# A change to a kernel

A Trainium2 kernel in raw Bass. Each change is traced through the code before it is run; then its result is given, and at the end why.

## The inputs

From the reference program:

~~~python
kernel_name = 'mk_seq_postln_d1_jaxref_r8_7f67aa'
~~~

The reference program's inputs, by name, type and shape:

~~~text
L0_attn_X: float32 [1, 1024, 256]
L0_attn_W_in: float32 [768, 256]
L0_attn_b_in: float32 [768]
L0_attn_W_out: float32 [256, 256]
L0_attn_b_out: float32 [256]
L0_ffn_gate_w: float32 [256, 8]
L0_ffn_fc1_w: float32 [8, 256, 256]
L0_ffn_fc1_b: float32 [8, 256]
L0_ffn_fc2_w: float32 [8, 256, 256]
L0_ffn_fc2_b: float32 [8, 256]
L0_ffn_alpha: float32 [8]
~~~

## The kernel

This version passes the check below. Parts that the changes do not touch are left out, as marked.

~~~python
from contextlib import ExitStack
import numpy as np
import concourse.bass as bass
from concourse import mybir
ALU = mybir.AluOpType
PE, DVE, SP = mybir.EngineType.PE, mybir.EngineType.DVE, mybir.EngineType.SP
BF16 = mybir.dt.bfloat16
I32 = mybir.dt.int32
ACT = mybir.ActivationFunctionType
AX_X = mybir.AxisListType.X
F32 = mybir.dt.float32
F32R = mybir.dt.float32r
P = 128
ROPE_THETA = 10000.0
LN_EPS = 1e-5
NORM_FLOOR = 1e-12
SLOT_TILES = 14
STEPS = 21
W1_SLOTS = 4
ROUTED = 7
DENSE_BEHIND = 2
POOL_DENSE = 3
GATHERED_FIRST = 5
OUT_LOW = 32
HOT_GROUPS = ((0, 8), (8, 14))
MASKED = -3.0e38
WARM_LOADS = 11
def layer_kernel(nc, x_tok, x_t, w_kv_t, w_q_t, w_out_t, b_rows, b_out, rope_tok, rope_t,
                 columns, tables, expert_w, fc2_b, out, x1_rows, pair_rows):
    _, T, D = x_tok.shape
    S = T * P
    KD = D // P
    E = expert_w.shape[0]
    ROT = 2 * rope_tok.shape[-1]
    HALF = rope_tok.shape[-1]
    NH = S // 512
    TPH = T // NH
    TS = SLOT_TILES
    RT = ROUTED
    FIRST_ROUTED = T - RT
    assert (D, KD, NH, E, T) == (256, 2, 2, 8, 8)
    with ExitStack() as ctx:
        def sb(name, shape, dt=F32):
            return ctx.enter_context(nc.sbuf_tensor(name, shape, dt))
        def sem(name):
            return ctx.enter_context(nc.semaphore(name))
        ps = ctx.enter_context(nc.psum_tensor("ps", [P, 8, 512], F32))
        early = sb("early", [P, 4 * S])
        xT = early[:, 0:KD * S].rearrange("p (k s) -> p k s", k=KD)
        wkv = sb("wkv", [P, KD, 2 * D])
# ... lines 51 to 67 left out
        def table(n):
            at[0] += n
            return tab[:, at[0] - n:at[0]]
# ... lines 71 to 91 left out
        qT = sb("qT", [P, S])
# ... lines 93 to 95 left out
        acc = sb("acc", [P, T, D])
# ... lines 97 to 99 left out
        stats = sb("stats", [P, T, 6])
        mv = sb("mv", [P, T, 2])
        sd = sb("sd", [P, T])
        table_unused = sb("table_unused", [P, 2])
        rstd = sb("rstd", [P, T])
        shift = sb("shift", [P, T])
        ident = sb("ident", [P, P])
# ... lines 107 to 111 left out
        which = sb("which", [P, 2, T])
# ... lines 113 to 123 left out
        base = sb("base", [P, E], BF16)
# ... lines 125 to 141 left out
        w_parts = sb("w_parts", [P, 3, 2 * RT], BF16)
        step_w = sb("step_w", [P, 3, STEPS, 2 * RT], BF16)
        scatter_i = sb("scatter_i", [P, TS], I32)
        gather_i = sb("gather_i", [P, TS], I32)
        choice_i = sb("choice_i", [P, TS], I32)
        first = sb("first", [P, TS])
        passed = sb("passed", [P, STEPS, E - 1])
        eps_s = sb("eps_s", [P, STEPS])
        w_off = sb("w_off", [P, STEPS], I32)
        e_no = sb("e_no", [P, STEPS], I32)
        b_off = sb("b_off", [P, STEPS], I32)
        y_off = sb("y_off", [P, STEPS], I32)
        step_at = sb("step_at", [P, STEPS])
# ... lines 155 to 157 left out
        g0 = sb("g0", [P, 2, KD, P])
        y0 = sb("y0", [P, 2, D])
        g = sb("g", [P, 2, KD, P])
        w1_now = rT[:].rearrange("p a (b k d) -> p (a b) k d", b=W1_SLOTS // 2, k=KD)
        x1T = early[:, 0:KD * S].rearrange("p (t k c) -> p t k c", t=T, k=KD)
        xs = early
        y_acc = kv[:].rearrange("p t d -> p (t d)")
        def g_flat(half_no):
            return (gT_hi, gT_lo)[half_no][:].bitcast(F32).rearrange("p k s -> p (k s)")
        def xg(i):
            return g_flat(i // 8)[:, (i % 8) * D:(i % 8 + 1) * D]
        def pair(t, k):
            return g_flat(t // 4)[:, (t % 4) * 2 * D + k * D:(t % 4) * 2 * D + (k + 1) * D]
        l_wq, l_wout, l_brow, l_rtok, l_rT, l_cols, l_b2, l_b2_all, l_x, l_bo = (
# ... lines 172 to 175 left out
        l_pair = [sem(f"l_pair{t}") for t in range(T)]
        stored, x1_stored, scattered = sem("stored"), sem("x1_stored"), sem("scattered")
# ... lines 178 to 182 left out
        q_mm, q_raw_ok, qab_ok, q_other_ok, q_rot_ok, q_sum1_ok, q_hi_ok, q_rot_lo0_ok, q_rot_lo1_ok, q_pass_lo_ok = (
            sem(n) for n in "q_mm q_raw_ok qab_ok q_other_ok q_rot_ok q_sum1_ok q_hi_ok q_rot_lo0_ok q_rot_lo1_ok q_pass_lo_ok".split())
# ... lines 185 to 188 left out
            sem(n) for n in "ident0 ident_ok const_ok all_ones_ok earlier_ok".split())
        lg_mm, route, gap_ok, th_ok, wt_ok, alp_sel_ok, alp_of_ok, chosen_ok, base_ok, pos_mm, keys_ok, tile_id_ok, hot_ok, inv_mm, idx_ok, scatter_ok, w_parts_ok, step_w_ok, w_mm, first_ok, w_off_ok, y_off_ok, w_side, b_off_ok, w_step_ok, e_no_ok = (
            sem(n) for n in "lg_mm route gap_ok th_ok wt_ok alp_sel_ok alp_of_ok chosen_ok base_ok pos_mm keys_ok tile_id_ok hot_ok inv_mm idx_ok scatter_ok w_parts_ok step_w_ok w_mm first_ok w_off_ok y_off_ok w_side b_off_ok w_step_ok e_no_ok".split())
        xs_mm, xs_ok, fc1_mm, g_ok, fc2_mm, acc0_ok, y_read, y_ok = (
            sem(n) for n in "xs_mm xs_ok fc1_mm g_ok fc2_mm acc0_ok y_read y_ok".split())
        w1_in = [sem(f"w1_in{i}") for i in range(W1_SLOTS)]
        x0T_ok, comb0_ok, comb0T_mm, comb0T_ok, d_fc1_mm, d_g_ok, d_fc2_mm, d_y_ok, d_sum_ok, d_add_ok, pool_sum_ok = (
            sem(n) for n in "x0T_ok comb0_ok comb0T_mm comb0T_ok d_fc1_mm d_g_ok d_fc2_mm d_y_ok d_sum_ok d_add_ok pool_sum_ok".split())
        sum2_ok, stats2_ok, mv2_ok, sd2_ok, rstd2_ok, shift2_ok, out_ok, out_dve_ok = (
            sem(n) for n in "sum2_ok stats2_ok mv2_ok sd2_ok rstd2_ok shift2_ok out_ok out_dve_ok".split())
        def raw(part):
            return part.bitcast(F32)
        def half(n):
            return slice(n * 512, (n + 1) * 512)
        def tile(t):
            return slice(t * P, (t + 1) * P)
        POOL_ROTATES = ((0, 2), (2, 4), (4, 6), (6, 8))
        def pairs(ap):
            return ap.rearrange("p t (c i) -> p t c i", c=2)
        def rotary_product(t0, t1, part, c):
            tiles = slice(t0, t1)
            return (pairs((rot_a, rot_b)[part][:, tiles, :])[:, :, c, :],
                    pairs(kv[:, tiles, 0:ROT])[:, :, c if part == 0 else 1 - c, :], rtok[:, part, tiles, :])
        def rotary_sum(t0, t1, c):
            tiles = slice(t0, t1)
            return (pairs(kv[:, tiles, 0:ROT])[:, :, c, :], pairs(rot_a[:, tiles, :])[:, :, c, :],
                    pairs(rot_b[:, tiles, :])[:, :, c, :])
        EVEN, ODD = slice(0, HALF), slice(HALF, ROT)
        Q_BANK = ((4, 5), (0, 1))
        X1T_BANK = (2, 3, 0, 2, 3, 0, 2, 3)
        LG_BANK, POS_BANK, INV_BANK = 1, 4, 1
        COMB_BANK = 2
        INV_AT, W_AT = 128, 256
        W_BANK = INV_BANK
        def x1T_before(t):
            return (t + 1) // 2, t // 2
        def loaded(engine, row, most, reason, s0=0, s1=STEPS):
            _, values = nc.values_load_multi_w_load_instructions(row[0:1, s0:s1], engines=[engine], min_val=0, max_val=most,
                                                                 skip_runtime_bounds_check_because=reason)
            return list(values)
        XS_BANK, H_BANK, Y_BANK = (0, 2), (3, 6), (5, 7)
        POOL_SUMS = (2, 4, 6)
        DENSE_AHEAD = E - DENSE_BEHIND
        def dense_expert(n):
            return n if n < DENSE_AHEAD else E + DENSE_AHEAD - n
        DENSE_LAST = (E - 1, E - 2)
        def two(bank, i):
            return ps[:, bank[i % 2], 0:D]
        block = ctx.enter_context(nc.Block())
        @block.sync
        def _(sp):
            def load_x_t(c):
                part = slice(c * 256, (c + 1) * 256)
                sp.dma_start(xT[:, :, part], x_t[:, :, part]).then_inc(l_xT[c], 16)
            sp.dma_start(wkv[:, 0, :], w_kv_t[:, 0, :]).then_inc(l_wkv[0], 16)
            load_x_t(0)
            sp.dma_start(wkv[:, 1, :], w_kv_t[:, 1, :]).then_inc(l_wkv[1], 16)
            load_x_t(1)
            sp.dma_start(bkv[:], b_rows.partition_broadcast(P)).then_inc(l_brow, 16)
            load_x_t(2)
            load_x_t(3)
            sp.dma_start(bo[:], b_out).then_inc(l_bo, 16)
            sp.dma_start(rtok[:], rope_tok).then_inc(l_rtok, 16)
            sp.dma_start(wq[:], w_q_t).then_inc(l_wq, 16)
            sp.dma_start(acc[:], x_tok).then_inc(l_x, 16)
            sp.dma_start(cols[:], columns).then_inc(l_cols, 16)
            sp.dma_start(rT[:], rope_t).then_inc(l_rT, 16)
            sp.dma_start(wout[:], w_out_t).then_inc(l_wout, 16)
            sp.dma_start(b2[:], fc2_b).then_inc(l_b2, 16)
            sp.dma_start(b2_all[:], fc2_b.rearrange("e d -> (e d)").partition_broadcast(P)).then_inc(l_b2_all, 16)
            sp.dma_start(tab[:], tables).then_inc(l_tab, 16)
            for e in range(E):
                sp.dma_start(wres[:, :, e, :], expert_w[e]).then_inc(l_exp, 16)
            for j in range(T // 2):
                if j < T // 2 - 1:
                    sp.wait_ge(x1_ok, 2 * j + 2)
                else:
                    sp.wait_ge(x1_last_ok, 2)
                sp.dma_start(x1_rows.rearrange("(p t) d -> p t d", t=T)[:, 2 * j:2 * j + 2, :],
                             x1[:, 2 * j:2 * j + 2, :]).then_inc(x1_stored, 16)
            sp.wait_ge(e_no_ok, 1)
            experts = loaded(SP, e_no, E - 1, "counts of E - 1 comparisons", 0, W1_SLOTS)
            for s in range(STEPS):
                if s == W1_SLOTS:
                    experts += loaded(SP, e_no, E - 1, "counts of E - 1 comparisons", W1_SLOTS, STEPS)
                if s >= W1_SLOTS:
                    sp.wait_ge(fc1_mm, s - W1_SLOTS + 1)
                sp.dma_start(w1_now[:, s % W1_SLOTS, :, :],
                             expert_w[bass.ds(experts[s], 1), :, 0:KD, :].rearrange("e p k d -> p (e k) d"))\
                  .then_inc(w1_in[s % W1_SLOTS], 16)
            sp.wait_ge(scattered, 16 * TS)
            for t in range(FIRST_ROUTED, T):
                sp.dma_start(g_flat(t // 4)[:, (t % 4) * 2 * D:(t % 4 + 1) * 2 * D],
                             pair_rows.rearrange("(p t k) d -> p (t k d)", t=T, k=2)
                             [:, t * 2 * D:(t + 1) * 2 * D]).then_inc(l_pair[t], 16)
            for j in range(T // 2):
                if j < T // 2 - 1:
                    sp.wait_ge(out_ok, 2 * j + 2)
                else:
                    sp.wait_ge(out_dve_ok, 2)
                sp.dma_start(out[2 * j * P:(2 * j + 2) * P, :].rearrange("(t p) d -> p t d", p=P),
                             z[:, 2 * j:2 * j + 2, :]).then_inc(stored, 16)
            sp.wait_ge(stored, 16 * (T // 2))
        @block.gpsimd
        def _(pool):
            g_ = nc.gpsimd
            g_.memset(raw(ones[:]), 1.0).then_inc(ones_ok, 1)
            g_.memset(ident[:], 0.0).then_inc(ident0, 1)
            g_.memset(eps[:], LN_EPS).then_inc(const_ok, 1)
            g_.memset(all_ones[:], 1.0).then_inc(all_ones_ok, 1)
            g_.memset(chosen[:, RT, :], 0.0).then_inc(all_ones_ok, 1)
            g_.iota(lane_key[:], pattern=[[1, P], [0, HOT_GROUPS[0][1]]], base=0, channel_multiplier=0,
                    allow_small_or_imprecise_dtypes=True).then_inc(keys_ok, 1)
            g_.iota(tile_key[:], pattern=[[P, TS], [0, 2 * RT]], base=0, channel_multiplier=0,
                    allow_small_or_imprecise_dtypes=True).then_inc(keys_ok, 1)
            g_.iota(step_key[:], pattern=[[1, STEPS], [0, 2 * RT]], base=-E, channel_multiplier=0,
                    allow_small_or_imprecise_dtypes=True).then_inc(keys_ok, 1)
            g_.iota(ids[:, 0, :], pattern=[[0, 2 * RT]], base=0, channel_multiplier=2 * T,
                    allow_small_or_imprecise_dtypes=True).then_inc(keys_ok, 1)
            g_.iota(ids[:, 1, :].rearrange("p (k t) -> p k t", k=2), pattern=[[1, 2], [2, RT]], base=2 * FIRST_ROUTED,
                    channel_multiplier=0, allow_small_or_imprecise_dtypes=True).then_inc(keys_ok, 1)
            g_.iota(step_at[:], pattern=[[D, STEPS]], base=0, channel_multiplier=0,
                    allow_small_or_imprecise_dtypes=True).then_inc(keys_ok, 1)
            pool.wait_ge(all_ones_ok, 1)
            g_.affine_select(out=earlier[:], in_=all_ones[:], compare_op=ALU.is_gt, fill=0.0, base=0,
                            pattern=[[1, P]], channel_multiplier=-1).then_inc(earlier_ok, 1)
            pool.wait_ge(ident0, 1)
            g_.affine_select(out=ident[:], in_=ident[:], compare_op=ALU.not_equal, fill=1.0, base=0,
                            pattern=[[-1, P]], channel_multiplier=1).then_inc(ident_ok, 1)
            pool.wait_ge(l_bo, 16)
            g_.tensor_copy(bo_parts[:], bo[:]).then_inc(bo_hi_ok, 1)
# ... lines 320 to 336 left out
            pool.wait_ge(q_raw_ok, 1)
            g_.tensor_tensor(qb[EVEN, 1, :], qT[ODD, half(1)], rT[ODD, 1, half(1)], ALU.mult).then_inc(q_other_ok, 1)
            pool.wait_ge(q_other_ok, 1)
            pool.wait_ge(qab_ok, 5)
            g_.tensor_tensor(qT[:, half(1)], qa[:, 1, :], qb[:, 1, :], ALU.add).then_inc(q_sum1_ok, 1)
            pool.wait_ge(q_hi_ok, 4)
            g_.tensor_tensor(gT_lo[:, 0, half(1)], qT[:, half(1)], raw(gT_hi[:, 0, half(1)]),
                            ALU.subtract).then_inc(q_rot_lo1_ok, 1)
            def gather(i):
                g_.indirect_dma_start(out=xg(i), out_offset=None, in_=x1_rows[:, :],
                                      in_offset=bass.IndirectOffsetOnAxis(ap=gather_i[:, i:i + 1], axis=0))\
                  .then_inc(x_in[i], 16)
            def scatter(i):
                pool.wait_ge(y_ok, i + E)
                g_.indirect_dma_start(out=pair_rows[:, :],
                                      out_offset=bass.IndirectOffsetOnAxis(ap=scatter_i[:, i:i + 1], axis=0),
                                      in_=y_acc[:, i * D:(i + 1) * D], in_offset=None)\
                  .then_inc(scattered, 16)
            def dense_add(n):
                pool.wait_ge(d_y_ok, n + 1)
                if n >= 1:
                    pool.wait_ge(d_sum_ok, n)
                g_.tensor_tensor(acc[:, 0, :], x1[:, 0, :] if n == 0 else acc[:, 0, :], y0[:, n % 2, :],
                                 ALU.add).then_inc(d_sum_ok, 1)
            sides = [0]
            def w_side_of(ins):
                sides[0] += 1
                ins.then_inc(w_side, 1)
                pool.wait_ge(w_side, sides[0])
            routed = slice(FIRST_ROUTED, T)
            pool.wait_ge(l_cols, 16)
            pool.wait_ge(chosen_ok, 1)
            g_.tensor_tensor(alp_sel[:].rearrange("p (k t) e -> p k t e", k=2), sel[:, :, routed, :],
                             alp.unsqueeze(1).unsqueeze(1).to_broadcast([P, 2, RT, E]), ALU.mult).then_inc(alp_sel_ok, 1)
            pool.wait_ge(wt_ok, 1)
            pool.wait_ge(alp_of_ok, 1)
            w_side_of(g_.tensor_tensor(w_of[:].rearrange("p (k t) -> p k t", k=2), wt[:, :, routed],
# ... lines 374 to 382 left out
            pool.wait_ge(x1_stored, 16 * (T // 2))
            pool.wait_ge(idx_ok, 1)
            for i in range(TS):
                if i >= GATHERED_FIRST:
                    pool.wait_ge(xs_ok, i - GATHERED_FIRST + 1)
                gather(i)
                if i == 1:
                    dense_add(2)
            pool.wait_ge(scatter_ok, 1)
            for i in range(TS):
                scatter(i)
            for t in POOL_SUMS:
                pool.wait_ge(l_pair[t], 16)
                g_.tensor_tensor(acc[:, t, :], pair(t, 0), pair(t, 1), ALU.add).then_inc(pool_sum_ok, 1)
        @block.scalar
        def _(act):
            a = nc.scalar
            def x_high(c):
                part = slice(c * 256, (c + 1) * 256)
                act.wait_ge(l_xT[c], 16)
                a.copy(fT_hi[:, :, part], xT[:, :, part]).then_inc(xT_hi_ok, 1)
            for k in range(KD):
                act.wait_ge(l_wkv[k], 16)
                a.copy(wkv_hi[:, k, :], wkv[:, k, :]).then_inc(wkv_hi_ok, 1)
                x_high(k)
            x_high(2)
# ... lines 409 to 411 left out
            def k_square(t):
                act.wait_ge(kv_ok, t + 1)
                a.activation(gT_lo[:, t // TPH, (t % TPH) * D:(t % TPH + 1) * D], kv[:, t, 0:D], ACT.Square,
                             accum_out=ksq[:, t:t + 1]).then_inc(ksq_ok, 1)
            def k_norm(n):
                act.wait_ge(ksq_ok, (n + 1) * TPH)
                q4 = slice(n * TPH, (n + 1) * TPH)
                a.activation(knorm[:, q4], ksq[:, q4], ACT.Sqrt).then_inc(knorm_ok, 1)
            def v_scaled(t):
                act.wait_ge(krec_ok, t // TPH + 1)
                a.activation(z[:, t, :], kv[:, t, D:2 * D], ACT.Copy, scale=krec[:, t:t + 1]).then_inc(vs_ok, 1)
            for t in range(TPH):
                k_square(t)
# ... lines 425 to 435 left out
            def q_raw():
                act.wait_ge(q_mm, 3)
                a.activation(qT[:, half(1)], ps[:, Q_BANK[1][0], :], ACT.Identity,
                             bias=bq[:, 0:1]).then_inc(q_raw_ok, 1)
            def q_pass(n):
                act.wait_ge(q_mm, 2 * n + 2)
                a.activation(gT_hi[:, 1, half(n)], ps[:, Q_BANK[n][1], :], ACT.Identity,
                             bias=bq[:, 1:2]).then_inc(q_hi_ok, 1)
            def q_rot_high(n):
                act.wait_ge((q_rot_ok, q_sum1_ok)[n], 1)
                a.copy(gT_hi[:, 0, half(n)], qT[:, half(n)]).then_inc(q_hi_ok, 1)
# ... lines 447 to 457 left out
            def root(j):
                act.wait_ge(mv_ok, 2 * j + 2)
                a.activation(sd[:, 2 * j:2 * j + 2], mv[:, 2 * j:2 * j + 2, 1], ACT.Sqrt,
                             bias=eps[:]).then_inc(sd_ok, 1)
            def x1_across(t):
                act.wait_ge(x1T_mm, t + 1)
                a.copy(x1T[:, t, :, :], ps[:, X1T_BANK[t], 0:D].rearrange("p (k c) -> p k c", k=KD))\
                 .then_inc(x1T_ok, 1)
            act.wait_ge(const_ok, 1)
            def normalise(j, src, dst, shifts, done):
                act.wait_ge(shifts, j + 1)
                for t in (2 * j, 2 * j + 1):
                    a.activation(dst[:, t, :], src[:, t, :], ACT.Identity, scale=rstd[:, t:t + 1],
                                 bias=shift[:, t:t + 1]).then_inc(done, 1)
# ... lines 472 to 484 left out
            def dense_gelu(e):
                act.wait_ge(d_fc1_mm, e + 1 if e < DENSE_AHEAD else DENSE_AHEAD + 1 + DENSE_LAST.index(e))
                if e >= 2:
                    act.wait_ge(d_fc2_mm, e - 1 if e < DENSE_AHEAD else DENSE_AHEAD + 1)
                for m in range(KD):
                    a.activation(g0[:, e % 2, m, :], two(H_BANK, e)[:, tile(m)], ACT.Gelu,
                                 bias=b1[:, e, m:m + 1]).then_inc(d_g_ok, 1)
            def dense_out(n):
                act.wait_ge(d_fc2_mm, n + 1)
                if n >= 2:
                    act.wait_ge(d_sum_ok, n - 1)
                e = dense_expert(n)
                a.activation(y0[:, n % 2, :], two(Y_BANK, n), ACT.Copy, scale=comb0[:, e:e + 1]).then_inc(d_y_ok, 1)
            def gelu(s):
                act.wait_ge(fc1_mm, s + 1)
                if s >= 2:
                    act.wait_ge(fc2_mm, s - 1)
                for m in range(KD):
                    a.activation(g[:, s % 2, m, :], two(H_BANK, s)[:, tile(m)], ACT.Gelu,
                                 bias=b1_flat[:, m:m + KD * (E - 1) + 1][:, bass.ds(b1_at[s], 1)]).then_inc(g_ok, 1)
            def residual(i):
                act.wait_ge(x_in[i], 16)
                a.activation(y_acc[:, i * D:(i + 1) * D], xg(i), ACT.Copy, scale=first[:, i:i + 1]).then_inc(acc0_ok, 1)
            dense_gelu(0)
            dense_gelu(1)
            act.wait_ge(gap_ok, 1)
            a.activation(th[:], gap[:], ACT.Tanh, scale=0.5).then_inc(th_ok, 1)
            act.wait_ge(comb0_ok, 1)
            dense_out(0)
            act.wait_ge(comb0T_mm, 1)
            a.copy(comb0T[:], ps[0:E, COMB_BANK, 0:P]).then_inc(comb0T_ok, 1)
            for e in range(2, DENSE_AHEAD):
                dense_gelu(e)
# ... lines 518 to 524 left out
                gelu(s)
                if s + 1 < TS:
                    residual(s + 1)
            for e in DENSE_LAST:
                dense_gelu(e)
            a.activation(table_unused[:, 1:2], eps[:], ACT.Sqrt)
            def root2(j):
                act.wait_ge(mv2_ok, 2 * j + 2)
                a.activation(sd[:, 2 * j:2 * j + 2], mv[:, 2 * j:2 * j + 2, 1], ACT.Sqrt,
                             bias=eps[:]).then_inc(sd2_ok, 1)
            def normalise2(j):
                act.wait_ge(shift2_ok, j + 1)
                for t in (2 * j, 2 * j + 1):
                    a.activation(z[:, t, :], acc[:, t, :], ACT.Identity, scale=rstd[:, t:t + 1],
                                 bias=shift[:, t:t + 1]).then_inc(out_ok, 1)
            root2(0)
            root2(1)
            normalise2(0)
            root2(2)
            normalise2(1)
# ... lines 545 to 547 left out
        def _(dve):
            v = nc.vector
            def kv_low(k):
                dve.wait_ge(wkv_hi_ok, k + 1)
                v.tensor_tensor(wkv_lo[:, k, :], wkv[:, k, :], raw(wkv_hi[:, k, :]),
                                ALU.subtract).then_inc(wkv_lo_ok, 1)
            def x_low(c):
                part = slice(c * 256, (c + 1) * 256)
                dve.wait_ge(xT_hi_ok, c + 1)
                v.tensor_tensor(fT_lo[:, :, part], xT[:, :, part], raw(fT_hi[:, :, part]),
                                ALU.subtract).then_inc(xT_lo_ok, 1)
            def kv_out(t):
                dve.wait_ge(kv_mm, t + 1)
                v.tensor_tensor(kv[:, t, :], ps[:, t % 4, :], bkv[:], ALU.add).then_inc(kv_ok, 1)
            def k_reciprocal(n):
                q4 = slice(n * TPH, (n + 1) * TPH)
                dve.wait_ge(knorm_ok, n + 1)
                v.tensor_scalar(kfloor[:, q4], knorm[:, q4], NORM_FLOOR, None, ALU.max).then_inc(kfloor_ok, 1)
                dve.wait_ge(kfloor_ok, n + 1)
                v.reciprocal(krec[:, q4], kfloor[:, q4]).then_inc(krec_ok, 1)
# ... lines 568 to 585 left out
            def q_turn(n, to, fr):
                v.scalar_tensor_tensor(out=qb[to, n, :], in0=ps[fr, Q_BANK[n][0], :], scalar=bq[fr, 0:1],
                                       in1=rT[fr, 1, half(n)], op0=ALU.add, op1=ALU.mult).then_inc(qab_ok, 1)
            def q_straight(n):
                v.scalar_tensor_tensor(out=qa[:, n, :], in0=ps[:, Q_BANK[n][0], :], scalar=bq[:, 0:1],
                                       in1=rT[:, 0, half(n)], op0=ALU.add, op1=ALU.mult).then_inc(qab_ok, 1)
            def q_pass_low(n):
                dve.wait_ge(q_hi_ok, (1, 3)[n])
                v.scalar_tensor_tensor(out=gT_lo[:, 1, half(n)], in0=ps[:, Q_BANK[n][1], :], scalar=bq[:, 1:2],
                                       in1=raw(gT_hi[:, 1, half(n)]), op0=ALU.add,
                                       op1=ALU.subtract).then_inc(q_pass_lo_ok, 1)
            def q_rotate():
                dve.wait_ge(qab_ok, 3)
                v.tensor_tensor(qT[:, half(0)], qa[:, 0, :], qb[:, 0, :], ALU.add).then_inc(q_rot_ok, 1)
# ... lines 600 to 625 left out
            def first_sum(j):
                for t in (2 * j, 2 * j + 1):
                    dve.wait_ge(o_mm, t + 1)
                    v.scalar_tensor_tensor(out=z[:, t, :], in0=acc[:, t, :], scalar=2.0, in1=ps[:, 4 + t % 4, 0:D],
                                           op0=ALU.mult, op1=ALU.add).then_inc(z_ok, 1)
            def first_stats(j):
                for t in (2 * j, 2 * j + 1):
                    dve.wait_ge(z_ok, t + 1)
                    v.bn_stats(stats[:, t, :], z[:, t, :]).then_inc(stats_ok, 1)
                for t in (2 * j, 2 * j + 1):
                    dve.wait_ge(stats_ok, t + 1)
                    v.bn_aggr(mv[:, t, :], stats[:, t, :]).then_inc(mv_ok, 1)
            def norm_scales(j, roots, recs, done):
                two = slice(2 * j, 2 * j + 2)
                dve.wait_ge(roots, j + 1)
                v.reciprocal(rstd[:, two], sd[:, two]).then_inc(recs, 1)
                dve.wait_ge(recs, j + 1)
                v.scalar_tensor_tensor(out=shift[:, two], in0=mv[:, two, 0], scalar=-1.0, in1=rstd[:, two],
                                       op0=ALU.mult, op1=ALU.mult).then_inc(done, 1)
            def x1_across(t):
                dve.wait_ge(x1T_mm, t + 1)
                v.tensor_copy(x1T[:, t, :, :], ps[:, X1T_BANK[t], 0:D].rearrange("p (k c) -> p k c", k=KD))\
                 .then_inc(x1T_odd_ok, 1)
# ... lines 649 to 662 left out
            def normalise_last(src, dst, roots, recs, done):
                dve.wait_ge(roots, T // 2)
                v.reciprocal(rstd[:, T - 2:T], sd[:, T - 2:T]).then_inc(recs, 1)
                dve.wait_ge(recs, T // 2)
                for t in (T - 2, T - 1):
                    v.tensor_scalar(dst[:, t, :], src[:, t, :], mv[:, t, 0:1], rstd[:, t:t + 1],
                                    ALU.subtract, ALU.mult).then_inc(done, 1)
# ... lines 670 to 673 left out
            def step(ins):
                steps[0] += 1
                ins.then_inc(route, 1)
                dve.wait_ge(route, steps[0])
            def per_tile(ap):
                return ap.unsqueeze(2).to_broadcast([P, T, E])
# ... lines 680 to 685 left out
            def largest(k, src):
                step(v.reduce_max(top[:, k, :], src, axis=AX_X))
                if k == 1:
                    v.tensor_tensor(gap[:], top[:, 0, :], top[:, 1, :], ALU.subtract).then_inc(gap_ok, 1)
                step(v.tensor_tensor(hit[:], src, per_tile(top[:, k, :]), ALU.is_equal))
                step(v.tensor_tensor(hit[:], hit[:], order_b, ALU.mult))
                step(v.reduce_max(which[:, k, :], hit[:], axis=AX_X))
                step(v.tensor_tensor(sel[:, k, :, :], order_b, per_tile(which[:, k, :]), ALU.is_equal))
# ... lines 694 to 729 left out
            v.tensor_tensor(tile_id[:], tile_hot[:].unsqueeze(1).to_broadcast([P, 2, TS, 2 * RT]),
                            ids[:].unsqueeze(2).to_broadcast([P, 2, TS, 2 * RT]), ALU.mult).then_inc(tile_id_ok, 1)
            for hot, (i0, i1) in zip(lane_hot, HOT_GROUPS):
                n = i1 - i0
                v.tensor_tensor(hot[:], lane_key[:, :, 0:n], lane_of[:, i0:i1].unsqueeze(1).to_broadcast([P, P, n]),
                                ALU.is_equal).then_inc(hot_ok, 1)
            step(v.scalar_tensor_tensor(out=step_of[:].rearrange("p (k t) -> p k t", k=2),
                                        in0=tile_of[:].rearrange("p (k t) -> p k t", k=2), scalar=1.0 / P,
# ... lines 738 to 743 left out
            dve.wait_ge(scatter_ok, 1)
            v.tensor_scalar(gather_i[:], scatter_i[:], 1, None, ALU.logical_shift_right).then_inc(idx_ok, 1)
            dve.wait_ge(w_parts_ok, 1)
            v.tensor_tensor(step_w[:], step_hot[:].unsqueeze(1).to_broadcast([P, 3, STEPS, 2 * RT]),
                            w_parts[:].unsqueeze(2).to_broadcast([P, 3, STEPS, 2 * RT]), ALU.mult).then_inc(step_w_ok, 1)
            v.tensor_scalar(w_off[:], eps_s[:], float(D), None, ALU.mult).then_inc(w_off_ok, 1)
            v.tensor_scalar(b_off[:], eps_s[:], float(KD), None, ALU.mult).then_inc(b_off_ok, 1)
            v.scalar_tensor_tensor(out=y_off[:], in0=eps_s[:], scalar=float(-D), in1=step_at[:],
                                   op0=ALU.mult, op1=ALU.add).then_inc(y_off_ok, 1)
            step(v.tensor_scalar(choice_i[:], scatter_i[:], 1, None, ALU.bitwise_and))
            v.tensor_scalar(first[:], choice_i[:], -1.0, 1.0, ALU.mult, ALU.add).then_inc(first_ok, 1)
            def x_evict(i):
                dve.wait_ge(xs_mm, i + 1)
                v.tensor_copy(xs[:, i * D:(i + 1) * D], two(XS_BANK, i)).then_inc(xs_ok, 1)
            def dense_add(n):
                dve.wait_ge(d_fc2_mm, n + 1)
                if n == POOL_DENSE:
                    dve.wait_ge(d_sum_ok, POOL_DENSE)
                else:
                    dve.wait_ge(d_add_ok, n - POOL_DENSE)
                e = dense_expert(n)
                if n == DENSE_AHEAD:
                    add = v.tensor_tensor(acc[:, 0, :], acc[:, 0, :], two(Y_BANK, n), ALU.add)
                else:
                    add = v.scalar_tensor_tensor(out=acc[:, 0, :], in0=two(Y_BANK, n), scalar=comb0[:, e:e + 1],
                                                 in1=acc[:, 0, :], op0=ALU.mult, op1=ALU.add)
                add.then_inc(d_add_ok, 1)
            dense_add(POOL_DENSE)
            dve.wait_ge(y_off_ok, 1)
# ... lines 773 to 784 left out
            def y_add(s):
                dve.wait_ge(fc2_mm, s + 1)
                at_expert = nc.s_assert_within(s * D - offs[s], 0, (E - 1) * D,
                                               skip_runtime_bounds_check_because="a step's expert is the step less its tile")
                v.tensor_tensor(y_plus[:, s % 2, :], two(Y_BANK, s), b2_all[:, bass.ds(at_expert, D)],
                                ALU.add).then_inc(y_read, 1)
                dve.wait_ge(y_read, s + 1)
                dve.wait_ge(acc0_ok, min(s + 1, TS))
                if s >= 1:
                    dve.wait_ge(y_ok, s)
                part = y_acc[:, bass.ds(offs[s], D)]
                v.scalar_tensor_tensor(out=part, in0=y_plus[:, s % 2, :], scalar=w_step[:, s:s + 1], in1=part,
                                       op0=ALU.mult, op1=ALU.add).then_inc(y_ok, 1)
            for s in range(STEPS + 1):
                if 3 <= s + 2 < TS:
                    x_evict(s + 2)
                if s >= 1:
                    y_add(s - 1)
            def last_sum(t):
                dve.wait_ge(l_pair[t], 16)
                v.tensor_tensor(acc[:, t, :], pair(t, 0), pair(t, 1), ALU.add).then_inc(sum2_ok, 1)
            def last_stats(j):
                for t in (2 * j, 2 * j + 1):
                    if t == 0:
                        dve.wait_ge(d_add_ok, E + 1 - POOL_DENSE)
                    elif t in POOL_SUMS:
                        dve.wait_ge(pool_sum_ok, POOL_SUMS.index(t) + 1)
                    else:
                        dve.wait_ge(sum2_ok, j + 1)
                    v.bn_stats(stats[:, t, :], acc[:, t, :]).then_inc(stats2_ok, 1)
                for t in (2 * j, 2 * j + 1):
                    dve.wait_ge(stats2_ok, t + 1)
                    v.bn_aggr(mv[:, t, :], stats[:, t, :]).then_inc(mv2_ok, 1)
            dense_add(DENSE_AHEAD + 1)
            dense_add(DENSE_AHEAD + 2)
            last_sum(1)
            last_stats(0)
            last_sum(3)
            norm_scales(0, sd2_ok, rstd2_ok, shift2_ok)
            last_stats(1)
            last_sum(5)
            norm_scales(1, sd2_ok, rstd2_ok, shift2_ok)
            last_stats(2)
            last_sum(7)
            norm_scales(2, sd2_ok, rstd2_ok, shift2_ok)
            last_stats(3)
            dve.wait_ge(sd2_ok, T // 2)
            v.reciprocal(rstd[:, T - 2:T], sd[:, T - 2:T]).then_inc(rstd2_ok, 1)
            dve.wait_ge(rstd2_ok, T // 2)
            for t in (T - 2, T - 1):
                v.tensor_scalar(z[:, t, :], acc[:, t, :], mv[:, t, 0:1], rstd[:, t:t + 1],
                                ALU.subtract, ALU.mult).then_inc(out_dve_ok, 1)
        @block.tensor
        def _(pe):
            def product(dst, terms, opened=False):
                for k, (lh, ll, rh, rl) in enumerate(terms):
                    nc.tensor.matmul(dst, lh, rh, start=k == 0 and not opened, stop=False)
                    nc.tensor.matmul(dst, lh, rl, start=False, stop=False)
                    last = nc.tensor.matmul(dst, ll, rh, start=False, stop=k == len(terms) - 1)
                return last
            def stay_warm(n, bank=1, at=0):
                for _ in range(n):
                    nc.tensor.matmul(ps[:, bank, at:at + P], raw(ones[:]), raw(ones[:]), start=True, stop=True)
# ... lines 848 to 861 left out
            def q_block(n, m):
                bank = Q_BANK[n][m]
                if bank < 4:
                    pe.wait_ge(kv_ok, 4 + bank + 1)
                product(ps[:, bank, :], [(wq_hi[:, k, tile(m)], wq_lo[:, k, tile(m)],
                                          fT_hi[:, k, half(n)], fT_lo[:, k, half(n)]) for k in range(KD)])\
                    .then_inc(q_mm, 1)
            def feature_sum(t):
                pe.wait_ge(vs_ok, t + 1)
                pe.wait_ge(rot_ok, t // 2 + 1)
                for k in range(KD):
                    last = nc.tensor.matmul(ps[:, 2 + k, 0:P], kv[:, t, tile(k)], z[:, t, tile(k)],
                                            start=t == 0, stop=t == T - 1)
                return last
# ... lines 876 to 897 left out
            def gate(t):
                even, odd = x1T_before(t + 1)
                if t % 2:
                    pe.wait_ge(x1T_odd_ok, odd)
                else:
                    pe.wait_ge(x1T_ok, even)
                for k in range(KD):
                    last = nc.tensor.matmul(ps[:, LG_BANK, t * E:(t + 1) * E], x1T[:, t, k, :], gw[:, k, :],
                                            start=k == 0, stop=k == KD - 1)
                last.then_inc(lg_mm, 1)
            def out_bias(t):
                nc.tensor.matmul(ps[:, 4 + t % 4, 0:D], ones[0:OUT_LOW + 1, :], bo_parts[:], start=True, stop=False)
# ... lines 910 to 945 left out
            def dense_fc1(e):
                if 2 <= e < DENSE_AHEAD:
                    pe.wait_ge(d_g_ok, 2 * e - 2)
                for m in range(KD):
                    for k in range(KD):
                        last = nc.tensor.matmul(two(H_BANK, e)[:, tile(m)], wres[:, k, e, tile(m)], x0T[:, k, :],
                                                start=k == 0, stop=k == KD - 1)
                last.then_inc(d_fc1_mm, 1)
            def dense_fc2(n):
                if 2 <= n < POOL_DENSE + 2:
                    pe.wait_ge(d_y_ok, n - 1)
                elif POOL_DENSE + 2 <= n <= DENSE_AHEAD:
                    pe.wait_ge(d_add_ok, n - POOL_DENSE - 1)
                if n == DENSE_AHEAD:
                    pe.wait_ge(comb0T_ok, 1)
                    nc.tensor.matmul(two(Y_BANK, n), comb0T[:], b2[:], start=True, stop=True).then_inc(d_fc2_mm, 1)
                    return
                e = dense_expert(n)
                pe.wait_ge(d_g_ok, 2 * e + 2 if e < DENSE_AHEAD else 2 * (DENSE_AHEAD + 1 + DENSE_LAST.index(e)))
                for k in range(KD):
                    last = nc.tensor.matmul(two(Y_BANK, n), g0[:, e % 2, k, :], wres[:, KD + k, e, :],
                                            start=k == 0, stop=k == KD - 1)
                last.then_inc(d_fc2_mm, 1)
            flat = chosen[:].rearrange("p t e -> p (t e)")
            def places():
                pe.wait_ge(earlier_ok, 1)
                pe.wait_ge(all_ones_ok, 2)
                pe.wait_ge(z_ok, T)
                pe.wait_ge(chosen_ok, 1)
                nc.tensor.matmul(ps[:, POS_BANK, 0:(RT + 1) * E], earlier[:], flat, start=True, stop=False)
                for back in range(1, RT):
                    nc.tensor.matmul(ps[:, POS_BANK, back * E:RT * E], all_ones[:], flat[:, 0:(RT - back) * E],
                                     start=False, stop=False)
                pe.wait_ge(base_ok, 1)
                nc.tensor.matmul(ps[:, POS_BANK, 0:(RT + 1) * E].rearrange("p (t e) -> p t e", e=E), all_ones[:],
                                 base[:].unsqueeze(1).to_broadcast([P, RT + 1, E]), start=False, stop=True).then_inc(pos_mm, 1)
            def pair_lane(i):
                group = 0 if i < HOT_GROUPS[0][1] else 1
                return lane_hot[group][:, :, i - HOT_GROUPS[group][0]]
            def inverted(group):
                pe.wait_ge(tile_id_ok, 1)
                pe.wait_ge(hot_ok, group + 1)
                for i in range(*HOT_GROUPS[group]):
                    last = nc.tensor.matmul(ps[:, INV_BANK, INV_AT:INV_AT + 2 * TS], pair_lane(i),
                                            tile_id[:, :, :, i].rearrange("p c j -> p (c j)"),
                                            start=i == 0, stop=i == 2 * RT - 1)
                return last
            def step_weights():
                pe.wait_ge(step_w_ok, 1)
                for i in range(2 * RT):
                    last = nc.tensor.matmul(ps[:, W_BANK, W_AT:W_AT + 3 * STEPS], pair_lane(i),
                                            step_w[:, :, :, i].rearrange("p c s -> p (c s)"),
                                            start=i == 0, stop=i == 2 * RT - 1)
                last.then_inc(w_mm, 1)
# ... lines 1000 to 1022 left out
            def x_across(i):
                pe.wait_ge(x_in[i], 16)
                if i >= 2:
                    pe.wait_ge(xs_ok, i - 1)
                for k in range(KD):
                    last = nc.tensor.transpose(two(XS_BANK, i)[:, tile(k)], xg(i)[:, tile(k)], ident[:])
                last.then_inc(xs_mm, 1)
            def weights(blk, s):
                return wres[:, blk, :, :].rearrange("p e d -> p (e d)")[:, bass.ds(e_off[s], D)]
# ... lines 1032 to 1046 left out
            def fc2(s):
                pe.wait_ge(g_ok, 2 * s + 2)
                if s >= 2:
                    pe.wait_ge(y_read, s - 1)
                else:
                    pe.wait_ge(d_add_ok, DENSE_AHEAD + 1 - POOL_DENSE)
                for k in range(KD):
                    last = nc.tensor.matmul(two(Y_BANK, s), g[:, s % 2, k, :], weights(KD + k, s),
                                            start=k == 0, stop=k == KD - 1)
                last.then_inc(fc2_mm, 1)
            pe.wait_ge(comb0T_ok, 1)
            x_across(0)
            x_across(1)
# ... lines 1060 to 1065 left out
                    pe.wait_ge(g_ok, 2 * STEPS - 2)
                    dense_fc1(DENSE_LAST[0])
                if s + 2 < TS:
                    x_across(s + 2)
                if s >= 1:
                    fc2(s - 1)
            dense_fc1(DENSE_LAST[1])
            pe.wait_ge(y_read, STEPS - 1)
            dense_fc2(DENSE_AHEAD + 1)
            pe.wait_ge(y_read, STEPS)
            dense_fc2(DENSE_AHEAD + 2)
def kernel(**inputs):
    import concourse.bacc as bacc
    from concourse.bass_utils import run_bass_kernel_spmd
    a = {k.replace("L0_", ""): np.asarray(v) for k, v in inputs.items()}
    x = a["attn_X"][0]
    S, D = x.shape
    T, KD, ROT = S // P, D // P, D // 2
    def blocks(m):
        return m.reshape(-1, P, m.shape[-1]).transpose(1, 0, 2)
# ... lines 1086 to 1097 left out
    E = a["ffn_gate_w"].shape[1]
# ... lines 1099 to 1109 left out
    def everywhere(row):
        return np.broadcast_to(np.asarray(row, dtype=np.float32).reshape(-1), (P, np.size(row)))
# ... lines 1112 to 1132 left out
    for name, value in arrays.items():
        value = np.ascontiguousarray(value)
        send[f"in_{name}"] = value
        args.append(nc.dram_tensor(f"in_{name}", value.shape, F32, kind="ExternalInput").ap())
    out = nc.dram_tensor("out", (S, D), F32, kind="ExternalOutput")
    scratch = [nc.dram_tensor(name, shape, F32, kind="Internal").ap()
# ... lines 1139 to 1143 left out
~~~

## The check

Each version is built for the chip and then run in the instruction-level simulator with its race detector on. The run must end, and the outputs must be finite and agree with the reference within bounds. A version can fail by a data race, a semaphore race, a deadlock, NaN or inf, wrong values, a read of memory that it has not written, or a refusal by the build. The simulator fills memory that was never written with NaN and refuses most reads of bytes that still belong to an earlier tile.

## Change 1, to the kernel above

~~~diff
--- before.py
+++ after.py
@@ -20,6 +20,7 @@
 ROUTED = 7
 DENSE_BEHIND = 2
 POOL_DENSE = 3
+HELD = SLOT_TILES - 1
 GATHERED_FIRST = 5
 OUT_LOW = 32
 HOT_GROUPS = ((0, 8), (8, 14))
@@ -145,6 +146,8 @@
         gather_i = sb("gather_i", [P, TS], I32)
         choice_i = sb("choice_i", [P, TS], I32)
         first = sb("first", [P, TS])
+        held_row = sb("held_row", [P, 1])
+        zeros = sb("zeros", [P, 2 * D])
         passed = sb("passed", [P, STEPS, E - 1])
         eps_s = sb("eps_s", [P, STEPS])
         w_off = sb("w_off", [P, STEPS], I32)
@@ -161,6 +164,8 @@
         w1_now = rT[:].rearrange("p a (b k d) -> p (a b) k d", b=W1_SLOTS // 2, k=KD)
         x1T = early[:, 0:KD * S].rearrange("p (t k c) -> p t k c", t=T, k=KD)
         xs = early
+        token_row = qT[:, 0:RT * P]
+        held_hot = wkv[:].rearrange("p k d -> p (k d)")[:, 0:RT * P]
         y_acc = kv[:].rearrange("p t d -> p (t d)")
         def g_flat(half_no):
             return (gT_hi, gT_lo)[half_no][:].bitcast(F32).rearrange("p k s -> p (k s)")
@@ -192,10 +197,10 @@
         xs_mm, xs_ok, fc1_mm, g_ok, fc2_mm, acc0_ok, y_read, y_ok = (
             sem(n) for n in "xs_mm xs_ok fc1_mm g_ok fc2_mm acc0_ok y_read y_ok".split())
         w1_in = [sem(f"w1_in{i}") for i in range(W1_SLOTS)]
-        x0T_ok, comb0_ok, comb0T_mm, comb0T_ok, d_fc1_mm, d_g_ok, d_fc2_mm, d_y_ok, d_sum_ok, d_add_ok, pool_sum_ok = (
-            sem(n) for n in "x0T_ok comb0_ok comb0T_mm comb0T_ok d_fc1_mm d_g_ok d_fc2_mm d_y_ok d_sum_ok d_add_ok pool_sum_ok".split())
-        sum2_ok, stats2_ok, mv2_ok, sd2_ok, rstd2_ok, shift2_ok, out_ok, out_dve_ok = (
-            sem(n) for n in "sum2_ok stats2_ok mv2_ok sd2_ok rstd2_ok shift2_ok out_ok out_dve_ok".split())
+        x0T_ok, comb0_ok, comb0T_mm, comb0T_ok, d_fc1_mm, d_g_ok, d_fc2_mm, d_y_ok, d_sum_ok, d_add_ok, token_row_ok, held_row_ok, held_hot_ok, zeros_ok, l_zero, sum2_ok = (
+            sem(n) for n in "x0T_ok comb0_ok comb0T_mm comb0T_ok d_fc1_mm d_g_ok d_fc2_mm d_y_ok d_sum_ok d_add_ok token_row_ok held_row_ok held_hot_ok zeros_ok l_zero sum2_ok".split())
+        stats2_ok, mv2_ok, sd2_ok, rstd2_ok, shift2_ok, out_ok, out_dve_ok = (
+            sem(n) for n in "stats2_ok mv2_ok sd2_ok rstd2_ok shift2_ok out_ok out_dve_ok".split())
         def raw(part):
             return part.bitcast(F32)
         def half(n):
@@ -227,11 +232,18 @@
                                                                  skip_runtime_bounds_check_because=reason)
             return list(values)
         XS_BANK, H_BANK, Y_BANK = (0, 2), (3, 6), (5, 7)
-        POOL_SUMS = (2, 4, 6)
+        LOADS_ACT = (2, 4, 6)
+        HELD_BANK = (0, 1, 2, 4, 6, 3, 7)
+        def summed(t):
+            return acc[:, 0, :] if t == 0 else ps[:, HELD_BANK[t - FIRST_ROUTED], 0:D]
         DENSE_AHEAD = E - DENSE_BEHIND
         def dense_expert(n):
             return n if n < DENSE_AHEAD else E + DENSE_AHEAD - n
         DENSE_LAST = (E - 1, E - 2)
+        def load_pairs(queue, t):
+            queue.dma_start(g_flat(t // 4)[:, (t % 4) * 2 * D:(t % 4 + 1) * 2 * D],
+                            pair_rows.rearrange("(p t k) d -> p (t k d)", t=T, k=2)
+                            [:, t * 2 * D:(t + 1) * 2 * D]).then_inc(l_pair[t], 16)
         def two(bank, i):
             return ps[:, bank[i % 2], 0:D]
         block = ctx.enter_context(nc.Block())
@@ -259,6 +271,10 @@
             sp.dma_start(tab[:], tables).then_inc(l_tab, 16)
             for e in range(E):
                 sp.dma_start(wres[:, :, e, :], expert_w[e]).then_inc(l_exp, 16)
+            sp.wait_ge(zeros_ok, 1)
+            for t in range(FIRST_ROUTED, T):
+                sp.dma_start(pair_rows.rearrange("(p t k) d -> p (t k d)", t=T, k=2)[:, t * 2 * D:(t + 1) * 2 * D],
+                             zeros[:]).then_inc(l_zero, 16)
             for j in range(T // 2):
                 if j < T // 2 - 1:
                     sp.wait_ge(x1_ok, 2 * j + 2)
@@ -276,11 +292,10 @@
                 sp.dma_start(w1_now[:, s % W1_SLOTS, :, :],
                              expert_w[bass.ds(experts[s], 1), :, 0:KD, :].rearrange("e p k d -> p (e k) d"))\
                   .then_inc(w1_in[s % W1_SLOTS], 16)
-            sp.wait_ge(scattered, 16 * TS)
+            sp.wait_ge(scattered, 16 * HELD)
             for t in range(FIRST_ROUTED, T):
-                sp.dma_start(g_flat(t // 4)[:, (t % 4) * 2 * D:(t % 4 + 1) * 2 * D],
-                             pair_rows.rearrange("(p t k) d -> p (t k d)", t=T, k=2)
-                             [:, t * 2 * D:(t + 1) * 2 * D]).then_inc(l_pair[t], 16)
+                if t not in LOADS_ACT:
+                    load_pairs(sp, t)
             for j in range(T // 2):
                 if j < T // 2 - 1:
                     sp.wait_ge(out_ok, 2 * j + 2)
@@ -295,6 +310,7 @@
             g_.memset(raw(ones[:]), 1.0).then_inc(ones_ok, 1)
             g_.memset(ident[:], 0.0).then_inc(ident0, 1)
             g_.memset(eps[:], LN_EPS).then_inc(const_ok, 1)
+            g_.memset(zeros[:], 0.0).then_inc(zeros_ok, 1)
             g_.memset(all_ones[:], 1.0).then_inc(all_ones_ok, 1)
             g_.memset(chosen[:, RT, :], 0.0).then_inc(all_ones_ok, 1)
             g_.iota(lane_key[:], pattern=[[1, P], [0, HOT_GROUPS[0][1]]], base=0, channel_multiplier=0,
@@ -364,6 +380,10 @@
                 ins.then_inc(w_side, 1)
                 pool.wait_ge(w_side, sides[0])
             routed = slice(FIRST_ROUTED, T)
+            pool.wait_ge(q_rot_lo0_ok, 1)
+            pool.wait_ge(q_rot_lo1_ok, 1)
+            g_.iota(token_row.rearrange("p (t c) -> p t c", t=RT), pattern=[[1, RT], [T, P]], base=FIRST_ROUTED,
+                    channel_multiplier=0, allow_small_or_imprecise_dtypes=True).then_inc(token_row_ok, 1)
             pool.wait_ge(l_cols, 16)
             pool.wait_ge(chosen_ok, 1)
             g_.tensor_tensor(alp_sel[:].rearrange("p (k t) e -> p k t e", k=2), sel[:, :, routed, :],
@@ -389,11 +409,14 @@
                 if i == 1:
                     dense_add(2)
             pool.wait_ge(scatter_ok, 1)
-            for i in range(TS):
+            pool.wait_ge(token_row_ok, 1)
+            pool.wait_ge(held_row_ok, 1)
+            pool.wait_ge(l_zero, 16 * RT)
+            for i in range(HELD):
                 scatter(i)
-            for t in POOL_SUMS:
-                pool.wait_ge(l_pair[t], 16)
-                g_.tensor_tensor(acc[:, t, :], pair(t, 0), pair(t, 1), ALU.add).then_inc(pool_sum_ok, 1)
+                if i < RT:
+                    g_.tensor_scalar(held_hot[:, tile(i)], token_row[:, tile(i)], held_row[:, 0:1], None,
+                                     ALU.is_equal).then_inc(held_hot_ok, 1)
         @block.scalar
         def _(act):
             a = nc.scalar
@@ -528,6 +551,9 @@
             for e in DENSE_LAST:
                 dense_gelu(e)
             a.activation(table_unused[:, 1:2], eps[:], ACT.Sqrt)
+            act.wait_ge(scattered, 16 * HELD)
+            for t in LOADS_ACT:
+                load_pairs(act, t)
             def root2(j):
                 act.wait_ge(mv2_ok, 2 * j + 2)
                 a.activation(sd[:, 2 * j:2 * j + 2], mv[:, 2 * j:2 * j + 2, 1], ACT.Sqrt,
@@ -535,7 +561,7 @@
             def normalise2(j):
                 act.wait_ge(shift2_ok, j + 1)
                 for t in (2 * j, 2 * j + 1):
-                    a.activation(z[:, t, :], acc[:, t, :], ACT.Identity, scale=rstd[:, t:t + 1],
+                    a.activation(z[:, t, :], summed(t), ACT.Identity, scale=rstd[:, t:t + 1],
                                  bias=shift[:, t:t + 1]).then_inc(out_ok, 1)
             root2(0)
             root2(1)
@@ -752,6 +778,8 @@
                                    op0=ALU.mult, op1=ALU.add).then_inc(y_off_ok, 1)
             step(v.tensor_scalar(choice_i[:], scatter_i[:], 1, None, ALU.bitwise_and))
             v.tensor_scalar(first[:], choice_i[:], -1.0, 1.0, ALU.mult, ALU.add).then_inc(first_ok, 1)
+            dve.wait_ge(idx_ok, 1)
+            v.tensor_copy(held_row[:], gather_i[:, HELD:HELD + 1]).then_inc(held_row_ok, 1)
             def x_evict(i):
                 dve.wait_ge(xs_mm, i + 1)
                 v.tensor_copy(xs[:, i * D:(i + 1) * D], two(XS_BANK, i)).then_inc(xs_ok, 1)
@@ -800,39 +828,30 @@
                     x_evict(s + 2)
                 if s >= 1:
                     y_add(s - 1)
-            def last_sum(t):
-                dve.wait_ge(l_pair[t], 16)
-                v.tensor_tensor(acc[:, t, :], pair(t, 0), pair(t, 1), ALU.add).then_inc(sum2_ok, 1)
             def last_stats(j):
                 for t in (2 * j, 2 * j + 1):
                     if t == 0:
                         dve.wait_ge(d_add_ok, E + 1 - POOL_DENSE)
-                    elif t in POOL_SUMS:
-                        dve.wait_ge(pool_sum_ok, POOL_SUMS.index(t) + 1)
                     else:
-                        dve.wait_ge(sum2_ok, j + 1)
-                    v.bn_stats(stats[:, t, :], acc[:, t, :]).then_inc(stats2_ok, 1)
+                        dve.wait_ge(sum2_ok, t)
+                    v.bn_stats(stats[:, t, :], summed(t)).then_inc(stats2_ok, 1)
                 for t in (2 * j, 2 * j + 1):
                     dve.wait_ge(stats2_ok, t + 1)
                     v.bn_aggr(mv[:, t, :], stats[:, t, :]).then_inc(mv2_ok, 1)
             dense_add(DENSE_AHEAD + 1)
             dense_add(DENSE_AHEAD + 2)
-            last_sum(1)
             last_stats(0)
-            last_sum(3)
+            last_stats(1)
             norm_scales(0, sd2_ok, rstd2_ok, shift2_ok)
-            last_stats(1)
-            last_sum(5)
+            last_stats(2)
             norm_scales(1, sd2_ok, rstd2_ok, shift2_ok)
-            last_stats(2)
-            last_sum(7)
+            last_stats(3)
             norm_scales(2, sd2_ok, rstd2_ok, shift2_ok)
-            last_stats(3)
             dve.wait_ge(sd2_ok, T // 2)
             v.reciprocal(rstd[:, T - 2:T], sd[:, T - 2:T]).then_inc(rstd2_ok, 1)
             dve.wait_ge(rstd2_ok, T // 2)
             for t in (T - 2, T - 1):
-                v.tensor_scalar(z[:, t, :], acc[:, t, :], mv[:, t, 0:1], rstd[:, t:t + 1],
+                v.tensor_scalar(z[:, t, :], summed(t), mv[:, t, 0:1], rstd[:, t:t + 1],
                                 ALU.subtract, ALU.mult).then_inc(out_dve_ok, 1)
         @block.tensor
         def _(pe):
@@ -1069,11 +1088,25 @@
                     x_across(s + 2)
                 if s >= 1:
                     fc2(s - 1)
+            def from_held(t):
+                nc.tensor.matmul(summed(t), held_hot[:, tile(t - FIRST_ROUTED)], y_acc[:, HELD * D:(HELD + 1) * D],
+                                 start=True, stop=False)
             dense_fc1(DENSE_LAST[1])
             pe.wait_ge(y_read, STEPS - 1)
             dense_fc2(DENSE_AHEAD + 1)
+            pe.wait_ge(held_hot_ok, RT)
+            pe.wait_ge(y_ok, STEPS)
+            for t in (1, 2, 3, 4):
+                from_held(t)
             pe.wait_ge(y_read, STEPS)
             dense_fc2(DENSE_AHEAD + 2)
+            pe.wait_ge(d_add_ok, DENSE_AHEAD + 2 - POOL_DENSE)
+            for t in (5, 6, 7):
+                from_held(t)
+            for t in range(FIRST_ROUTED, T):
+                pe.wait_ge(l_pair[t], 16)
+                nc.tensor.matmul(summed(t), ident[:], pair(t, 0), start=False, stop=False)
+                nc.tensor.matmul(summed(t), ident[:], pair(t, 1), start=False, stop=True).then_inc(sum2_ok, 1)
 def kernel(**inputs):
     import concourse.bacc as bacc
     from concourse.bass_utils import run_bass_kernel_spmd
~~~

### Trace

1. The hunks in order.
   - `HELD = 13` is added, with new SBUF `held_row` [P,1] and `zeros` [P,512].
   - New views: `token_row` over `qT[:, 0:896]` and `held_hot` over 896 of `wkv`'s 1024 floats.
   - Semaphores `token_row_ok`, `held_row_ok`, `held_hot_ok`, `zeros_ok` and `l_zero` come in; `pool_sum_ok` goes.
   - `LOADS_ACT`, `HELD_BANK`, `summed` and `load_pairs` are added.
   - SP writes seven zero DMAs into `pair_rows`, waits for `16 * HELD`, and loads t = 1, 3, 5, 7.
   - Pool adds a memset and an iota, scatters 13 tiles and builds seven `held_hot` blocks; its sums go.
   - ACT loads t = 2, 4, 6 and reads `summed(t)`.
   - DVE copies `held_row`, drops `last_sum`, and takes statistics from `summed(t)`.
   - PE adds `from_held` and two identity matmuls per tile.

2. Is every pair still counted once? There are 7*128*2 = 1792 pairs, which is 14*128, so tile 13 is full. Rows of `pair_rows` follow `(p t k)`, so the scatter index is 16p+2t+k. `gather_i`, its shift by one, is 8p+t. The iota gives `FIRST_ROUTED` + t' + 8c: block 0, lane 5 gives 41, which is token p=5, t=1. Block 6, lane 127 gives 7+1016 = 1023. The matmul yields, for output lane c, the sum over pair lanes whose token is (c,t) of `y_acc` tile 13. A token with both choices in tile 13 gets both. The indices match, and all are exact in fp32.

3. What do the DRAM rows of tile 13 hold? For t = 1..7 SP writes `zeros[:]` to columns 512t..512t+511 of a 4096-wide row, after `zeros_ok` 1. Each DMA adds 16 to `l_zero`, and Pool waits for 112, the full total, before `scatter(0)`. A scattered row therefore lands after its zero, and an unscattered one stays finite zero. Several DMAs share `l_zero`, but only the full sum is waited on, which satisfies the Trainium skill's DMA page on shared completion semaphores.

4. The wait on `scattered` drops to 208. `scatter(i)` runs for i = 0..12, each adding 16, so 208 is again the full total. `scatter(12)` waits for `y_ok` 20. Tile i is final at `y_ok` i+8, as before: 8 for i=0, 14 for i=6, 20 for i=12.

5. Could a pair load overwrite an `xg` still being read? t=6 lands in `g_flat(1)[1024:1536]`, the place of `xg(12)` and `xg(13)`. Their readers are `x_across(13)` and `residual(13)`. `y_add(13)` waits for `acc0_ok` 14; `x_evict(13)` waits for `xs_mm` 14 and precedes later `y_add`s whose `y_ok` the scatters need. With `y_ok` at 20 both are behind. t=7 lies in the places of 14 and 15, which hold no gather. SP's and ACT's destinations are disjoint and `l_pair[t]` has one producer each.

6. Who owns `qT` before the iota? Printed readers are ACT's `q_rot_high`, Pool's `q_other` product and the low-part subtractions. Pool waits for `q_hi_ok` 4 earlier, then for both `q_rot_lo0_ok` and `q_rot_lo1_ok`. These cover both halves. For `wkv`, the readers are the ACT high copy and the DVE low subtraction, both upstream of everything that leads to `y_ok` 8. Parts of the declarations are left out, so an unseen alias cannot be tested.

7. `held_row`: DVE waits `idx_ok` 1, copies I32 to F32, and Pool waits `held_row_ok`. Pool also waits `token_row_ok`. The comparison touches SBUF only, with a [P,1] F32 scalar, so GpSimd's lack of PSUM access is not met. PE waits `held_hot_ok` 7, after all seven blocks.

8. Banks: t=1..7 take 0, 1, 2, 4, 6, 3, 7. The first four follow `y_ok` 21. Banks 0 and 2 were last evicted by `x_evict(12)` and `x_evict(13)`. Banks 1 and 4 held routing results that DVE consumed before the expert loop. Bank 5 is left to `dense_fc2(8)`.

9. Are 6, 3 and 7 free? `dense_fc1(7)` used bank 6, and `dense_fc2(7)` waited `d_g_ok` 14, so its gelu has read it. `dense_fc1(6)` used bank 3, and `dense_fc2(8)` waited `d_g_ok` 16. Bank 7 holds `dense_fc2(7)`: `dense_add` runs for n = 3..8, so n=7 brings `d_add_ok` to 5. PE waits for 6+2-3 = 5 before `from_held(7)`. An off-by-one would have shown here; the number is the right one.

10. Accumulation: `from_held` opens each bank with `start=True`, and the two identity products add with `start=False`. Seven groups are open at once, yet each has its own bank. The Trainium skill's PSUM page makes the clear cover only the bank and quadrants written, so none wipes another's partial sum. All operands are plain fp32 views, N = 256 fits a bank, and the contracted rows are all finite.

11. Readers of `summed(t)`: PE raises `sum2_ok` in order 1..7, once each at `stop=True`. `last_stats` waits for t itself: 1 for tile 1, 4 for tile 4, 7 for tile 7. Tile 0 waits `d_add_ok` 9-3 = 6, the total. ACT's `normalise2(0)` reads bank 0 after `shift2_ok` 1, by which time DVE has left bank 0 and is on another one. The last DVE `tensor_scalar` pair reads banks 3 and 7, while ACT has 4 and 6 for tiles 4 and 5. Each instruction has one PSUM tensor input, and its output goes to SBUF.

12. Is there a cycle? DVE's `y_add(20)` needs only fc2 of step 20, issued before PE's `y_ok` 21 wait. Pool's held blocks need `y_ok` at most 14 when i=6. ACT's `scattered` wait sits after both last gelus, so PE gets `d_g_ok` 16 first. DVE's `dense_add(7)` needs `d_fc2_mm` 8, issued before that PE wait. In the tail, `last_stats(1)` precedes `norm_scales(0)`; `root2(0)` and `root2(1)` get `mv2_ok` 2 and 4. `norm_scales(1)` follows `last_stats(2)`, and ACT's `root2(2)` needs 6, which that supplies. No wait closes on itself.

13. Space grows by about 2 KiB per partition; the total cannot be formed from the printed lines. Semaphores grow by four net.

14. Weighing: no fault was found. The riskiest new access is `from_held(7)` into bank 7 while dense output may still be read there, closed by `pe.wait_ge(d_add_ok, DENSE_AHEAD + 2 - POOL_DENSE)`. What remains open is an unseen alias of `qT` or `wkv`. The forecast is a pass.

Verdict before the run: it passes the check (chance of passing: 83 in 100).

### Result

The version passed the check. It also gave the right result on a Trainium2 chip.

## Why change 1 passed

A near version failed with a data race:

~~~text
RaceCondition: Single-core race (core 0)
WRITE(qT) without proper synchronization with prior op READ(qT) which is Pool instruction #48, but this WRITE is only synchronized with Pool instructions through #47.
Prior Instruction I-345 :  PL TensorTensor wait:S[q_hi_ok]>=4 out=[dt.float32r@gT_lo_set+512:[[2048, 128], [1, 512]]] in=[dt.float32@qT_set+512:[[1024, 128], [1, 512]], dt.float32@gT_hi_set+512:[[2048, 128], [1, 512]]] op=AluOpType.subtract  update:S[q_rot_lo1_ok]++1
Current Instruction I-347 :  PL Iota wait:S[q_rot_lo0_ok]>=1 out=[dt.float32@qT_set:[[1024, 128], [1, 896]]] pattern=[[1, 7], [8, 128]] base=1 channel_multiplier=0  update:S[token_row_ok]++1
~~~

From that version to this one:

~~~diff
--- before.py
+++ after.py
@@ -382,4 +382,5 @@
             routed = slice(FIRST_ROUTED, T)
             pool.wait_ge(q_rot_lo0_ok, 1)
+            pool.wait_ge(q_rot_lo1_ok, 1)
             g_.iota(token_row.rearrange("p (t c) -> p t c", t=RT), pattern=[[1, RT], [T, P]], base=FIRST_ROUTED,
                     channel_multiplier=0, allow_small_or_imprecise_dtypes=True).then_inc(token_row_ok, 1)
~~~

The easiest place to break is the reuse of `qT`. `token_row = qT[:, 0:RT * P]` covers floats 0 to 895. Pool's last subtraction reads `qT[:, half(1)]`, floats 512 to 1023, so the new iota overwrites 512 to 895 of what it reads. The line that keeps this right is `pool.wait_ge(q_rot_lo1_ok, 1)`. `q_rot_lo1_ok` is raised by that subtraction.

The near version lacked only this line. Its message names the pair: I-345, the TensorTensor that reads `qT_set+512` and updates `q_rot_lo1_ok`, and I-347, the Iota that writes 896 elements at `qT_set` and waits only for `q_rot_lo0_ok`. The write was ordered through Pool instruction #47, while the read is #48. The same queue did not count as order. The rule comes from the message: a Pool write over bytes that an earlier Pool instruction reads must be ordered after that read, by a wait that covers it or an explicit drain. The Trainium skill's GPSIMD page likewise says that consecutive Pool instructions are no barrier between the cores. Both operands start at partition 0, so each core would meet only its own partitions; whether the near version would go wrong on a chip is not run.

The trace in hindsight. The forecast was right. Step 6 decided it: it listed the subtractions as readers of `qT` and closed both halves with the two waits, which is the place the near version broke. Step 14 ranked bank 7 as riskier, but its wait also holds: `dense_add` for n = 3 to 7 gives `d_add_ok` 5.

Step 12 is false in "needs only fc2 of step 20": `y_add(20)` also waits for `y_read` 21, `acc0_ok` 14 and `y_ok` 20. None of these needs PE's later work, so no cycle follows. Step 5 names only the readers of `xg(13)`; `xg(12)` is read by `x_across(12)` and `residual(12)`, which come earlier on the same two engines and are covered by the same counts.

Steps 6 and 8 rested partly on left-out lines, for aliases of `qT` and `wkv` and for DVE's readers of banks 1 and 4. The pass settles these doubts and the space total of step 13 for the checker; the chip run gave the right result.

To carry over. When a change lets a Pool instruction overwrite a buffer that earlier code used, list every earlier reader and writer of those bytes, Pool's own last reader included, and match each to a semaphore wait that covers it or, for Pool's own, an explicit drain.
